# A change to a kernel

A Trainium2 kernel in raw Bass. Each change is traced through the code before it is run; then its result is given, and at the end why.

## The inputs

The reference program's inputs, by name, type and shape:

~~~text
x: float32 [128, 64, 128]
ctx_1024: float32 [128, 64, 128]
mask_BxS2_if1: int32 [128, 64]
mask_Bx1xSxS2_ik1: int32 [128, 1, 64, 64]
g_xattn: float32 [2]
g_ffn: float32 [2]
L0_xattn_Wq: float32 [128, 128]
L0_xattn_bq: float32 [128]
L0_xattn_Wk: float32 [128, 128]
L0_xattn_bk: float32 [128]
L0_xattn_Wv: float32 [128, 128]
L0_xattn_bv: float32 [128]
L0_xattn_Wo: float32 [128, 128]
L0_xattn_bo: float32 [128]
L0_ffn_gate_w: float32 [64, 128]
L0_ffn_gate_bias: float32 [64]
L0_ffn_eg_w: float32 [64, 64, 128]
L0_ffn_eu_w: float32 [64, 64, 128]
L0_ffn_ed_w: float32 [64, 128, 64]
L0_ffn_sg_w: float32 [128, 128]
L0_ffn_su_w: float32 [128, 128]
L0_ffn_sd_w: float32 [128, 128]
L1_xattn_Wq: float32 [128, 128]
L1_xattn_Wk: float32 [128, 128]
L1_xattn_Wv: float32 [128, 128]
L1_xattn_Wo: float32 [128, 128]
L1_xattn_bo: float32 [128]
L1_ffn_gate_w: float32 [8, 128]
L1_ffn_gate_up_proj: float32 [8, 1024, 128]
L1_ffn_down_proj: float32 [8, 128, 512]
~~~

## The kernel

This version passes the check below. Parts that the changes do not touch are left out, as marked.

~~~python
from contextlib import ExitStack
import numpy as np
import concourse.bass as bass
from concourse import mybir
F32 = mybir.dt.float32
F32R = mybir.dt.float32r
BF16 = mybir.dt.bfloat16
I32 = mybir.dt.int32
ACT = mybir.ActivationFunctionType
ALU = mybir.AluOpType
AX = mybir.AxisListType
P = 128
B, S, H = 128, 64, 128
# ... lines 14 to 16 left out
PAIRS = B * S // P
TILES = B * S // 512
# ... lines 19 to 23 left out
LOOK = 3
SCALES = (1.0 / float(np.sqrt(HD)), 1.0 / float(np.sqrt(H)))
EXPERTS = (64, 8)
TOP0 = 6
WEIGHTED = 32
CHUNKS = WEIGHTED + 1
# ... lines 30 to 33 left out
ROUTED = 8
DENSE = TILES - ROUTED
ROUTED_PAIRS = ROUTED * NT
SEGMENTS = ((ROUTED, ROUTED + DENSE // 2 - 1), (ROUTED + DENSE // 2, TILES - 1))
QUAD = 4
ROW_BLOCKS = ROUTED_PAIRS * TOP0 + E0
# ... lines 40 to 42 left out
QUARTER = ROUTED_PAIRS // QUARTERS
RINGS = 5
# ... lines 45 to 51 left out
def need(eng, sem, value, before=0):
    if isinstance(value, int) and value <= 0:
        return
    eng.wait_ge(sem, value + before)
class Step:
    def __init__(self, i, off, count, per=2):
        self.i, self.off, self.count, self.per = i, off, count, per
    def n(self, k=0):
        return self.i * self.per + (self.off + k)
# ... lines 61 to 68 left out
    def of_parity(self, m, k=0):
        return self.i * m + m * ((self.off + k) // 2 + 1)
    def has(self, k=0):
        return not isinstance(self.i, int) or 0 <= self.n(k) < self.count
def run_steps(eng, step, first, loop_from, loop_to, last, count):
    for p in range(first, loop_from):
# ... lines 75 to 83 left out
def build(nc, A, rotary, out):
# ... lines 85 to 90 left out
    with stack:
# ... lines 92 to 95 left out
        x_res = sb("x_res", [P, PAIRS, H])
        stats = sb("stats", [P, PAIRS, 6])
        mean = sb("mean", [P, PAIRS])
        rstd = sb("rstd", [P, PAIRS])
# ... lines 100 to 104 left out
        future = sb("future", [P, 2, S])
# ... lines 106 to 123 left out
        down = sb("down", [P, CHUNKS, P])
        w_nat = down[:, 0:4, :]
        bias_row = down[0:1, 6:8, :]
        bias_perm = down[0:1, 8:12, :].rearrange("p (a q) h -> p a q h", a=2)
# ... lines 128 to 159 left out
        x_norm = [area(H) for _ in range(2)]
# ... lines 161 to 169 left out
        keep_in = [area(2 * S).bitcast(I32).rearrange("p (b k) -> p b k", b=2) for _ in range(2)]
# ... lines 171 to 175 left out
        masked = [sb(f"masked{i}", [P, 2, S], BF16) for i in range(2)]
# ... lines 177 to 204 left out
        weight_of = cos_sin[:].rearrange("p a b s -> p (a b s)")[:, 0:ROUTED_PAIRS * TOP0]
# ... lines 206 to 279 left out
        names_attn = ["small_in", "w_turned", "bias_turned", "bias_v_kept", "attn_ready",
                      "stats_done", "cleared",
                      "x_norm", "ctx0", "ctx1", "keep0", "keep1", "turned_in", "xc_t", "projected", "v_projected", "rot_terms",
                      "rot_sum", "qk_rot", "k_blocks", "v_blocks", "masked", "qk", "row_max", "shifted", "exp",
                      "p_turned", "probs_t", "pv", "rsum", "heads_out", "heads_turned", "heads_t", "y", "x_mid",
                      "x_new"]
        names_moe = ["w_turned", "w_hi", "w_lo", "w_down", "router_in",
                     "sentinels", "stats_done",
                     "x_norm", "x_turned", "x_hi", "x_lo", "logits", "squashed", "rt", "weights_turned", "weight_t",
                     "w_stored", "wide0", "wide1", "wide2",
                     "gate_up", "silu", "gated", "hidden", "down", "y_kept", "y_turned", "x_new",
                     "chosen", "ranked", "placed", "tables", "turned_tables", "rows_filled", "rows", "sent", "weights",
# ... lines 292 to 301 left out
        names_sparse = ["w_turned", "w_hi", "w_lo", "w_down", "router_in", "stats_done",
                        "x_norm", "x_turned", "x_t", "logits", "exp", "rt", "rows",  "scattered0",
                        "scattered1", "block_in0", "block_in1", "b_turned", "x_hi", "x_lo", "gate_up", "silu",
# ... lines 305 to 307 left out
        weights_dram = [nc.dram_tensor(f"token_weights{i}", [64, 512], F32).ap() for i in range(2)]
# ... lines 309 to 313 left out
        def experts_done(eng):
            eng.wait_ge(sm[0]["x_new"], TILES)
            eng.wait_ge(sm[0]["mixed"], ROUTED_PAIRS * TOP0)
# ... lines 317 to 334 left out
        def attn_stream(eng, L, s):
# ... lines 336 to 340 left out
            def step(p):
                if p.has(1):
                    q = p.parity(1)
                    need(eng, s["turned_in"], p.n(), had["turned_in"])
# ... lines 345 to 347 left out
                need(eng, s["masked"], p.n(-1), had["masked"])
                keep = s[f"keep{p.parity()}"]
                if L == 0:
# ... lines 351 to 353 left out
                    eng.dma_start(keep_in[p.parity()].rearrange("p b k -> p (b k)"),
                                  keep0_dram[bass.ds(p.times(P), P)].partition_broadcast(P)).then_inc(keep, 16)
                else:
                    for h in range(2):
                        eng.dma_start(keep_in[p.parity()][S * h:S * h + S],
                                      keep1_dram[bass.ds(p.times(P), P), :].rearrange("(b q) k -> q b k", b=2))\
                           .then_inc(keep, 16)
            run_steps(eng, step, -1, 4, 59, PAIRS - 1, PAIRS)
        def stage_jobs(L):
            jobs = []
            if L == 0:
                for kind, w, shared in (("gate", "eg_w", "sg_w"), ("up", "eu_w", "su_w"), ("down", "ed_w", "sd_w")):
                    full, sh = A[f"L0_ffn_{w}"], A[f"L0_ffn_{shared}"]
                    for j in range(8):
                        if kind == "down":
# ... lines 369 to 373 left out
            else:
                gup, dp = A["L1_ffn_gate_up_proj"], A["L1_ffn_down_proj"]
                for kind in ("gate", "up", "down"):
                    for e in range(8):
                        if kind == "down":
# ... lines 379 to 384 left out
        def split(L, kind):
            return kind != "down"
# ... lines 387 to 389 left out
        def moe_loads(eng, L, m):
            if L == 1:
                experts_done(eng)
            E = EXPERTS[L]
# ... lines 394 to 397 left out
            for j, (src, n, kind, c) in enumerate(stage_jobs(L)):
# ... lines 399 to 401 left out
                if kind == "down" and L == 0 and n == 4:
                    dst = dst.rearrange("p c (e i) -> p (c e) i", e=2)
                elif n == 1 or (kind == "down" and L == 1):
                    dst = dst.rearrange("p c h -> p (c h)")
                eng.dma_start(dst, src).then_inc(staged[buf], 16)
        def sparse_sync(eng, m):
# ... lines 408 to 421 left out
            def finish(c):
# ... lines 423 to 428 left out
                if c.has(-2):
                    need(eng, m["x_new"], c.n(-1))
                    eng.dma_start(o_dram[:, bass.ds(c.times(2 * NT, -2), 2 * NT), :],
                                  x_res[:, bass.ds(c.times(2 * NT, -2), 2 * NT), :]).then_inc(out_done, 16)
# ... lines 433 to 435 left out
        def chunks(t, c=0):
            return t if t < ROUTED else ROUTED + (t - ROUTED) * CHUNKS + c
        def dense_sync(eng, m):
# ... lines 439 to 445 left out
            def spread_weight(t, c):
                g = (t - ROUTED) * WEIGHTED + c
                if g >= WBUFS:
                    t0, c0 = divmod(g - WBUFS, WEIGHTED)
                    need(eng, m["hidden"], chunks(ROUTED + t0, c0 + 1))
                need(eng, m["w_stored"], 32 * (t - ROUTED + 1))
                for h in range(2):
                    row = weights_dram[t % 2][2 * c + h:2 * c + h + 1, :]
                    eng.dma_start(wide_weight[g % WBUFS][INTER0 * h:INTER0 * h + INTER0, :],
                                  row.squeeze(0).partition_broadcast(INTER0)).then_inc(m[f"wide{g % WBUFS}"], 16)
# ... lines 456 to 471 left out
            for first, last in SEGMENTS:
                for t in range(first, last + 1):
                    for c in range(WBUFS if t == first and t > ROUTED else 0, WEIGHTED):
# ... lines 475 to 479 left out
                if last + 1 < TILES:
                    for c in range(WBUFS):
                        spread_weight(last + 1, c)
                    eng.wait_ge(m["sent"], 16 * ROUTED_PAIRS * TOP0)
                    run_quads(quad, QUADS + 5)
        @block.sync
        def _(sp):
            sp.dma_start(cos_sin[:], rotary).then_inc(const_dma, 16)
            attn_loads(sp, 0, sa[0])
            for c in range(4):
                sp.dma_start(x_res[:, 16 * c:16 * c + 16, :], x_dram[:, 16 * c:16 * c + 16, :]).then_inc(x_in[c], 16)
# ... lines 491 to 497 left out
        def attn_pool(eng, L, s):
# ... lines 499 to 509 left out
            def step(p):
                if p.has(-3):
                    need(eng, s["x_mid"], p.n(-2), had["x_mid"])
                    need(eng, s["k_blocks"], p.times(2, 2) if p.has(1) else 2 * PAIRS, had["k_blocks"])
                    row = x_res[:, bass.ds(p.n(-3), 1), :].squeeze(1)
                    g.tensor_tensor(row, row, bias_o[:], ALU.add).then_inc(s["x_new"], 1)
                if p.has(2):
                    par = p.parity()
                    if L == 0:
                        need(eng, s["rot_terms"], p.n(3), had["rot_terms"])
                        need(eng, s["qk_rot"], p.n(2), had["qk_rot"])
                        g.tensor_tensor(rot_sum, rot_terms[:, 0], rot_terms[:, 1], ALU.add).then_inc(s["rot_sum"], 1)
                        need(eng, s["rot_sum"], p.n(3), had["rot_sum"])
                        need(eng, s["qk"], p.n(1), had["qk"])
                        need(eng, s["k_blocks"], p.times(2, 2), had["k_blocks"])
                        g.tensor_tensor(qk_rot[par], rot_sum, bias_rot[:].rearrange("p q b s -> p q (b s)"), ALU.add)\
                         .then_inc(s["qk_rot"], 1)
                    need(eng, s["qk_rot"], p.n(3), had["qk_rot"])
                    need(eng, s["qk"], p.n(1), had["qk"])
                    need(eng, s["x_new"], p.n(-2), had["x_new"])
                    for b in range(2):
                        g.tensor_tensor(k_blocks[par][:, b],
                                        qk_rot[par][:, 1, S * b:S * b + S].unsqueeze(1).to_broadcast([P, HP, S]),
                                        half_mask[:].unsqueeze(2).to_broadcast([P, HP, S]), ALU.mult)\
                         .then_inc(s["k_blocks"], 1)
            run_steps(eng, step, -2, 4, 59, PAIRS + 2, PAIRS)
        def dense_pool(eng, m):
            g = nc.gpsimd
            eng.wait_ge(sa[0]["x_new"], PAIRS)
            eng.wait_ge(sa[0]["heads_t"], PAIRS)
            g.memset(rt_masked, ABSENT).then_inc(m["sentinels"], 1)
            g.memset(rt_group, ABSENT).then_inc(m["sentinels"], 1)
            g.memset(rt_keys, ABSENT).then_inc(m["sentinels"], 1)
            g.memset(rt_gkeys, ABSENT).then_inc(m["sentinels"], 1)
            g.memset(rows_so_far, 1.0).then_inc(m["sentinels"], 1)
            eng.wait_ge(m["rows_filled"], 16 * PAIRS)
            for n in range(ROUTED_PAIRS):
                if n % QUARTER == 0:
# ... lines 548 to 554 stand in the diff
                eng.wait_ge(m[f"q_out{r}"], 16 * QUADS // 4)
            for n in range(ROUTED_PAIRS):
                r = n % RINGS
# ... lines 558 to 563 stand in the diff
        def sparse_pool(eng, m):
            eng.wait_ge(fill_done, 16 * DENSE)
            def scatter_rows(p):
                par = p.parity()
                need(eng, m["rows"], p.times(2, 1))
                nc.gpsimd.tensor_tensor(ticks[0:1, bass.ds(p.n(PAIRS + BLOCKS), 1)], one[:], one[:], ALU.add)
                for n in range(2):
                    for k in range(TOP1):
                        eng.indirect_dma_start(rows_dram,
                                               bass.IndirectOffsetOnAxis(ap=slot_now[par][n][:, k:k + 1], axis=0),
                                               row_out[par][n][:, k, :], None).then_inc(m[f"scattered{par}"], 16)
            run_steps(eng, scatter_rows, 0, 2, PART_PAIRS // 2 - 3, PART_PAIRS // 2 - 1, PART_PAIRS // 2)
            def scatter_late(j):
                par = j.parity()
                need(eng, m["rows"], j.n(PART_PAIRS + 1))
                nc.gpsimd.tensor_tensor(ticks[0:1, bass.ds(j.n(), 1)], one[:], one[:], ALU.add)
                eng.indirect_dma_start(rows_dram, bass.IndirectOffsetOnAxis(ap=slot_now[par][0][:, 0:1], axis=0),
# ... lines 581 to 597 left out
        def _(pool):
# ... lines 599 to 602 left out
            g.memset(future[:], 1.0).then_inc(consts, 1)
# ... lines 604 to 627 left out
            g.affine_select(out=future[:], in_=future[:], compare_op=ALU.is_ge, fill=0.0, base=-1,
# ... lines 629 to 635 left out
            for h in range(2):
                rows = slice(S * h, S * h + S)
                pool.wait_ge(consts, CONSTS - 3 + h)
                g.tensor_copy(future[rows, 1 - h, :], future[rows, h, :]).then_inc(consts, 1)
# ... lines 640 to 646 left out
        RT, TABLES = 28, 14
# ... lines 648 to 668 left out
        def attn_pe(eng, L, s):
# ... lines 670 to 673 left out
            def scores_of(par):
# ... lines 675 to 677 left out
                for h, b in quarters:
                    rows = slice(S * h, S * h + S)
                    t.matmul(dst(h, b), spread[rows, 0, :], masked[par][rows, b, :].unsqueeze(1).to_broadcast([S, HP, S]),
# ... lines 681 to 686 left out
                mm.then_inc(s["qk"], 1)
            def step(p):
                par = p.parity()
                if p.has():
                    need(eng, s["k_blocks"], p.times(2, 1), had["k_blocks"])
                    need(eng, s["masked"], p.n(1), had["masked"])
# ... lines 693 to 712 left out
                if p.has(3):
                    q = p.parity(3)
                    need(eng, s["x_norm"], p.n(4), had["x_norm"])
                    need(eng, s[f"ctx{q}"], p.of_parity(16, 3), had[f"ctx{q}"])
                    need(eng, s["heads_out"], p.n(-1), had["heads_out"])
                    need(eng, s["xc_t"], p.n(3), had["xc_t"])
                    t.transpose(ps_a[:, 0:P], x_norm[q], ident[:])
                    t.transpose(ps_a[:, P:2 * P], ctx_in[q], ident[:]).then_inc(s["turned_in"], 1)
# ... lines 721 to 752 left out
        def moe_pe_setup(eng, L, m):
            t = nc.tensor
            E = EXPERTS[L]
# ... lines 756 to 768 left out
        def run_segment(slot, first, last):
            for c in range(-LOOK, 0):
                slot(first, c, last)
            for t in range(first, last + 1):
# ... lines 773 to 783 left out
        def dense_pe(eng, m):
            t_ = nc.tensor
            C, E = CHUNKS, EXPERTS[0]
# ... lines 787 to 809 left out
            def shared(t):
# ... lines 811 to 813 left out
                three_passes(shared_up_ps[:], up_hi, up_lo, WEIGHTED, t % 2).then_inc(m["gate_up"], 1)
            def shared_down(t):
                need(eng, m["hidden"], t + 1)
                need(eng, m["x_new"], t)
                for q in range(NT):
                    mm = t_.matmul(shared_y_ps[:, P * q:P * q + P], hidden[t % 2][:, P * q:P * q + P],
                                   down[:, WEIGHTED, :], start=True, stop=True)
                mm.then_inc(m["down"], 1)
# ... lines 822 to 846 left out
            def hook(t, c):
                if c == 2 and (t - 1 >= ROUTED) and t not in [first for first, _ in SEGMENTS]:
# ... lines 849 to 853 left out
                if c == 6:
                    need(eng, m["x_norm"], t + 2)
# ... lines 856 to 866 left out
            def gate_up(t, c):
                if c == 0:
                    need(eng, m["x_lo"], t + 1)
                need(eng, m["silu"], chunks(t, c - 2))
                need(eng, m["gated"], chunks(t, c - 2) - ROUTED)
                three_passes(gate_ps[c % 3], gate_hi, gate_lo, c, t % 2)
                three_passes(up_ps[c % 3], up_hi, up_lo, c, t % 2).then_inc(m["gate_up"], 1)
            def down_product(t, c):
                need(eng, m["hidden"], chunks(t, c + 1))
                if c == 0:
                    need(eng, m["y_kept"], t - ROUTED)
                t_.matmul(y_ps[:], down[:, c, :], hidden[c % HBUFS], start=(c == 0), stop=(c == C - 1))\
                  .then_inc(m["down"], 1)
            def slot(t, c, last):
                nxt = ahead(t, c, LOOK, last)
                if nxt:
                    gate_up(*nxt)
# ... lines 884 to 896 left out
            def quad(j):
# ... lines 898 to 900 left out
                if j.has():
# ... lines 902 to 905 left out
                    for b in range(QUAD):
                        first = packed[at] // E ** b % E * INTER0
                        dst = q_both_ps[j.ring(2)][:, P * b:P * b + P].rearrange("p (a i) -> p a i", a=2)
                        toks = slice(P * b, P * b + P)
                        w_hi, w_lo = [w[:, :, bass.ds(first, INTER0)] for w in (both_hi_by_expert, both_lo_by_expert)]
# ... lines 911 to 918 left out
                if j.has(-1):
                    need(eng, m["q_hidden_t"], j.n())
                    need(eng, m["q_y_kept"], j.n(-2))
                    for b in range(QUAD):
                        toks = slice(P * b, P * b + P)
                        mm = t_.matmul(q_y_ps[j.ring(2, -1)][:, toks], q_hidden_t[j.ring(2, -1)][:, b, :],
                                       down[:, bass.ds(packed[at - 1] // (2 * E ** b) % (E // 2), 1), :].squeeze(1),
# ... lines 926 to 938 left out
            for t in range(ROUTED + 1):
                need(eng, m["x_norm"], t + 1)
# ... lines 941 to 956 left out
            for first, last in SEGMENTS:
                run_segment(slot, first, last)
                if last + 1 < TILES:
                    need(eng, m["silu"], chunks(last + 1))
                    need(eng, m["gated"], chunks(last + 1) - ROUTED)
# ... lines 962 to 972 left out
        def sparse_pe(eng, m):
            t_ = nc.tensor
            def turn_and_route(t):
                par = t.parity()
                if t.has():
                    need(eng, m["x_norm"], t.n(1))
# ... lines 979 to 996 left out
            def turn_rows(j):
# ... lines 998 to 1000 left out
                need(eng, m[f"block_in{par}"], j.of_parity(16))
# ... lines 1002 to 1008 left out
            def step(j):
# ... lines 1010 to 1012 left out
                first, first_down = pair_chunks[j.off % 2]
# ... lines 1014 to 1019 left out
                if j.has(-3):
                    need(eng, m["h_t"], j.n(-2))
                    need(eng, m["y_kept"], j.n(-3))
                    for c in range(4):
                        mm = t_.matmul(ps_b[:, 0:P], b_hidden_t[j.parity(-3)][:, P * c:P * c + P],
                                       down[:, bass.ds(first_down + c, 1), :].squeeze(1),
# ... lines 1026 to 1028 left out
                if j.has():
# ... lines 1030 to 1032 left out
                    for dst, hi, lo in ((gate_ps[par], gate_hi, gate_lo), (up_ps[par], up_hi, up_lo)):
                        w_hi = hi[:, bass.ds(first, 4), :].rearrange("p c h -> p (c h)")
                        w_lo = lo[:, bass.ds(first, 4), :].rearrange("p c h -> p (c h)")
# ... lines 1036 to 1038 left out
                    mm.then_inc(m["gate_up"], 1)
# ... lines 1040 to 1051 left out
        def attn_act(eng, L, s):
# ... lines 1053 to 1055 left out
            def step(p):
# ... lines 1057 to 1068 left out
                if p.has(3):
                    need(eng, s["turned_in"], p.n(4), had["turned_in"])
                    need(eng, s["v_projected"], p.n(2), had["v_projected"])
                    a.copy(xc_t[p.parity(3)].rearrange("p a b -> p (a b)"), ps_a[:, 0:2 * P]).then_inc(s["xc_t"], 1)
                if p.has(-1):
                    need(eng, s["pv"], p.n(-1), had["pv"])
                    for half in range(2):
                        need(eng, s["p_turned"], p.times(2, -1, half + 1), had["p_turned"])
                        a.copy(probs_t[:, 4 * half:4 * half + 4].rearrange("p a b -> p (a b)"),
                               ps_t[:, 512 * half:512 * half + 512]).then_inc(s["probs_t"], 1)
                if L == 1 and p.has(2):
                    need(eng, s["projected"], p.n(3), had["projected"])
                    need(eng, s["qk"], p.n(1), had["qk"])
# ... lines 1082 to 1088 left out
        def moe_act_setup(eng, L, m):
            a = nc.scalar
            E = EXPERTS[L]
# ... lines 1092 to 1096 left out
            for j, (_, n, kind, c) in enumerate(stage_jobs(L)):
                eng.wait_ge(m["w_turned"], j + 2)
                dst = {"gate": gate_hi, "up": up_hi, "down": down}[kind]
                ins = a.copy(dst[:, c:c + n, :].rearrange("p c h -> p (c h)"), setup_ps[j % 4][:, 0:P * n])
                ins.then_inc(m["w_hi" if split(L, kind) else "w_down"], 1)
        def dense_act(eng, m):
            a = nc.scalar
            C, E = CHUNKS, EXPERTS[0]
            def keep_y(t):
                need(eng, m["down"], chunks(t, C))
                need(eng, m["y_turned"], t - ROUTED)
                a.copy(y_t, y_ps[:]).then_inc(m["y_kept"], 1)
            def split_x(t, src):
                need(eng, m["x_turned"], t + 1)
                need(eng, m["gate_up"], chunks(t - 1))
# ... lines 1112 to 1121 left out
            def slot(t, c, last):
# ... lines 1123 to 1126 left out
                nxt = ahead(t, c, LOOK, last)
                if nxt:
                    u, k = nxt
                    need(eng, m["gate_up"], chunks(u, k + 1))
                    need(eng, m["gated"], chunks(u, k - 1) - ROUTED)
# ... lines 1132 to 1157 left out
            for t in range(ROUTED + 1):
                split_x(t, turned_ps[t % 2])
                squash(t, logits_ps)
                if t < ROUTED:
                    need(eng, m["gate_up"], t + 1)
# ... lines 1163 to 1166 left out
            for first, last in SEGMENTS:
                run_segment(slot, first, last)
                keep_y(last)
                if last + 1 < TILES:
                    need(eng, m["gated"], chunks(last + 1) - ROUTED)
# ... lines 1172 to 1175 left out
        def sparse_act(eng, m):
# ... lines 1177 to 1186 left out
            def keep_rows(j):
                if j.has():
                    need(eng, m["b_turned"], j.n(1))
                    need(eng, m["gate_up"], j.n(-1))
                    a.copy(x_hi[j.parity()][:, 0:P], ps_c[:, 0:P]).then_inc(m["x_hi"], 1)
            def step(j):
                keep_rows(Step(j.i, j.off + 1, BLOCKS))
                if j.has():
                    need(eng, m["gate_up"], j.n(1))
# ... lines 1196 to 1213 left out
        def layer_norm_scales(eng, s, k):
# ... lines 1215 to 1217 left out
            v.tensor_tensor(ln_tmp[:, 0, :], me, mo, ALU.subtract).then_inc(norm_link, 1)
            v.tensor_tensor(ln_tmp[:, 1, :], qe, qo, ALU.add).then_inc(norm_link, 1)
            v.tensor_tensor(mean[:], me, mo, ALU.add).then_inc(norm_link, 1)
# ... lines 1221 to 1223 left out
            v.tensor_scalar(mean[:], mean[:], 0.5, None, ALU.mult).then_inc(norm_link, 1)
# ... lines 1225 to 1229 left out
            v.reciprocal(rstd[:], ln_tmp[:, 0, :]).then_inc(norm_link, 1)
            eng.wait_ge(norm_link, 7 * k + 7)
        def attn_dve_setup(eng, L, s):
# ... lines 1233 to 1240 left out
            if L == 0:
                for j in range(2):
                    src = ps_a[:, P * j:P * j + P].rearrange("p (h j r) -> p h r j", h=HEADS, r=2)
                    for half in range(2):
                        for ab in range(2):
                            dst = wqk[:, 2 * ab + j, :].rearrange("p (h r j) -> p h r j", h=HEADS, r=2)
                            v.tensor_copy(dst[:, :, half, :], src[:, :, (half + ab) % 2, :])
                rows = bias_row.rearrange("p q (h j r) -> p q h r j", h=HEADS, r=2)
                for ab in range(2):
                    for half in range(2):
                        dst = bias_perm[:, ab].rearrange("p q (h r j) -> p q h r j", h=HEADS, r=2)
                        for q in range(2):
                            ins = v.tensor_copy(dst[:, q, :, half, :], rows[:, q, :, (half + ab) % 2, :])
                        ins.then_inc(s["bias_turned"], 1)
# ... lines 1255 to 1282 left out
        def moe_dve_setup(eng, L, m):
            v = nc.vector
            if L == 0:
                E = EXPERTS[0]
                eng.wait_ge(consts, CONSTS)
                eng.wait_ge(m["w_hi"], 1)
                v.tensor_tensor(router_lo[:], misc_ps[:, 0:E], router_hi[:].bitcast(F32), ALU.subtract)\
                 .then_inc(m["w_lo"], 1)
            split_weights(eng, L, m)
        def split_weights(eng, L, m):
            v = nc.vector
            n_lo = 0
            for j, (_, n, kind, c) in enumerate(stage_jobs(L)):
                if not split(L, kind):
                    continue
                n_lo += 1
                eng.wait_ge(m["w_hi"], n_lo + 1)
                hi, lo = (gate_hi, gate_lo) if kind == "gate" else (up_hi, up_lo)
                v.tensor_tensor(lo[:, c:c + n, :].rearrange("p c h -> p (c h)"), setup_ps[j % 4][:, 0:P * n],
                                hi[:, c:c + n, :].bitcast(F32).rearrange("p c h -> p (c h)"), ALU.subtract)\
                 .then_inc(m["w_lo"], 1)
        def attn_dve(eng, L, s):
            had = BEFORE[L]
            v = nc.vector
            m = sm[L]
            def step(p):
                par = p.parity()
                if p.has(-3):
                    need(eng, s["y"], p.n(-2), had["y"])
                    row = x_res[:, bass.ds(p.n(-3), 1), :].squeeze(1)
                    v.tensor_tensor(row, ps_d[:, P:2 * P], row, ALU.add).then_inc(s["x_mid"], 1)
                if p.has():
                    need(eng, s["qk"], p.n(1), had["qk"])
                    v.tensor_reduce(row_max[par], ps_s[:].rearrange("p (r k) -> p r k", k=S), AX.X, ALU.max)\
                     .then_inc(s["row_max"], 1)
                if p.has(4):
                    need(eng, s["turned_in"], p.n(3), had["turned_in"])
                    v.tensor_scalar(x_norm[par], x_res[:, bass.ds(p.n(4), 1), :].squeeze(1),
                                    mean[:, bass.ds(p.n(4), 1)], rstd[:, bass.ds(p.n(4), 1)],
                                    ALU.subtract, ALU.mult).then_inc(s["x_norm"], 1)
                if p.has():
                    need(eng, s["row_max"], p.n(1), had["row_max"])
                    need(eng, s["p_turned"], p.times(2, -1), had["p_turned"])
                    v.tensor_tensor(scores[par], ps_s[:].rearrange("p (r k) -> p r k", k=S),
                                    row_max[par].unsqueeze(2).to_broadcast([P, HEADS, S]), ALU.subtract)\
                     .then_inc(s["shifted"], 1)
                if L == 0 and p.has(2):
                    need(eng, s["projected"], p.n(3), had["projected"])
                    need(eng, s["rot_sum"], p.n(2), had["rot_sum"])
                    v.tensor_tensor(rot_terms, ps_b[:].rearrange("p (a q t) -> p a q t", a=2, q=2),
                                    cos_sin[:].rearrange("p a b s -> p a (b s)").unsqueeze(2)
                                    .to_broadcast([P, 2, 2, P]), ALU.mult).then_inc(s["rot_terms"], 1)
                if p.has(-4):
                    need(eng, s["x_new"], p.n(-3), had["x_new"])
                    v.bn_stats(stats[:, bass.ds(p.n(-4), 1), :].squeeze(1),
                               x_res[:, bass.ds(p.n(-4), 1), :].squeeze(1)).then_inc(m["stats_done"], 1)
                if p.has(2):
                    need(eng, s[f"keep{par}"], p.of_parity(16 if L == 0 else 32, 2), had[f"keep{par}"])
                    need(eng, s["qk"], p.n(1), had["qk"])
                    if L == 0:
                        ins = v.scalar_tensor_tensor(masked[par][:], keep_in[par], 0.0, future[:], ALU.is_equal, ALU.max)
                    else:
                        ins = v.tensor_scalar(masked[par][:], keep_in[par], 0.0, None, ALU.is_equal)
                    ins.then_inc(s["masked"], 1)
                if p.has(-1):
                    q = p.parity(-1)
                    need(eng, s["pv"], p.n(), had["pv"])
                    need(eng, s["heads_out"], p.n(-1), had["heads_out"])
                    by_chunk = ps_a[:, 0:V_COLS * HP].rearrange("p (c v) -> p c v", v=V_COLS)
                    by_head = row_rsum.rearrange("p (c j) -> p c j", j=2)
                    v.reciprocal(by_head, by_chunk[:, :, 2 * HD:]).then_inc(s["rsum"], 1)
                    need(eng, s["rsum"], p.n(), had["rsum"])
                    need(eng, s["heads_turned"], p.n(-2), had["heads_turned"])
                    src = by_chunk[:, :, 0:2 * HD].rearrange("p c (j d) -> p c j d", j=2)
                    v.tensor_tensor(heads_out[q].rearrange("p (c j d) -> p c j d", c=HP, j=2), src,
                                    by_head.unsqueeze(3).to_broadcast([P, HP, 2, HD]), ALU.mult)\
                     .then_inc(s["heads_out"], 1)
            run_steps(eng, step, -4, 4, 59, PAIRS + 3, PAIRS)
        def dense_dve(eng, m):
            v = nc.vector
            C, E, K = CHUNKS, EXPERTS[0], TOP0
            layer_norm_scales(eng, m, 1)
            eng.wait_ge(m["sentinels"], 5)
# ... lines 1366 to 1369 left out
            def route_stages(weight):
                return [
# ... lines 1372 to 1380 left out
                    [lambda: v.tensor_scalar(rt_gsel, rt_gmark[:, :, 0:8], TAKEN, None, ALU.is_equal)],
# ... lines 1382 to 1388 left out
                    [lambda: v.scalar_tensor_tensor(weight, rt_marked[:, :, 0:E], TAKEN,
                                                    rt_masked[:, :, 0:E], ALU.is_equal, ALU.mult)],
# ... lines 1391 to 1410 left out
            def normalise(t):
                need(eng, m["x_turned"], t if t > ROUTED else 0)
                for q in range(NT):
                    n = NT * t + q
                    ins = v.tensor_scalar(xs_norm[:, n, :] if t < ROUTED else xm_norm[:, q, :], x_res[:, n, :],
                                          mean[:, n:n + 1], rstd[:, n:n + 1], ALU.subtract, ALU.mult)
                ins.then_inc(m["x_norm"], 1)
            def split_x(t, src):
                need(eng, m["x_hi"], t + 1)
                v.tensor_tensor(x_lo[t % 2][:], src, x_hi[t % 2][:].bitcast(F32), ALU.subtract)\
                 .then_inc(m["x_lo"], 1)
            def choose(t):
                need(eng, m["rt"], RT * t + done[FIRST_WEIGHT])
                need(eng, m["ranked"], t)
                v.tensor_scalar(chosen_bf.rearrange("p (q e) -> p q e", q=NT), rt_marked[:, :, 0:E], TAKEN, None,
                                ALU.is_equal).then_inc(m["chosen"], 1)
# ... lines 1427 to 1437 left out
            def shared_hidden(t):
                need(eng, m["silu"], t + 1)
                need(eng, m["gate_up"], t + 1)
                need(eng, m["down"], t - 1)
                v.tensor_tensor(hidden[t % 2], shared_up_ps[:], silu_g[t % 2], ALU.mult).then_inc(m["hidden"], 1)
            def shared_out(t):
                need(eng, m["down"], t + 1)
                rows = x_res[:, NT * t:NT * t + NT, :]
# ... lines 1446 to 1463 left out
            def find_experts():
# ... lines 1465 to 1472 left out
                v.tensor_scalar(odd_half, odd_expert, upper[:, 0:1], None, ALU.is_equal).then_inc(m["tables"], 1)
# ... lines 1474 to 1482 left out
            LINKS = QUARTER + 6
            def find_rows(i, part):
                pairs = slice(QUARTER * i, QUARTER * i + QUARTER)
                before = TABLES + LINKS * i
                def link(ins):
                    ins.then_inc(m["tables"], 1)
                if part == 0:
                    eng.wait_ge(m["tables"], before)
                    link(v.tensor_tensor(place_all[:, pairs, :], place_all[:, pairs, :],
                                         first_row.unsqueeze(1).to_broadcast([P, QUARTER, E]), ALU.add))
                elif part < 3:
                    eng.wait_ge(m["tables"], before + 1)
                    half = QUARTER // 2
                    for n in range(QUARTER * i + half * (part - 1), QUARTER * i + half * part):
                        link(v.max(keys[:, n, :], place_all[:, n, :]))
                else:
                    eng.wait_ge(m["tables"], before + QUARTER + 1)
                    link(v.tensor_scalar(at_row, keys[:, pairs, :], -1.0 - CHOSEN, None, ALU.add))
                    eng.wait_ge(m["tables"], before + QUARTER + 2)
# ... lines 1502 to 1504 left out
                    eng.wait_ge(m["tables"], before + QUARTER + 4)
                    link(v.tensor_tensor(in_block, in_block, in_quad, ALU.bitwise_or))
                    eng.wait_ge(m["tables"], before + QUARTER + 6)
                    v.tensor_tensor(row_of[:, pairs, :], in_block, quad_row, ALU.bitwise_or).then_inc(m["rows"], 1)
            def find_weight(i):
                n, k = divmod(i, TOP0)
# ... lines 1511 to 1515 left out
                v.scalar_tensor_tensor(unread[i % 2], place_all[:, n, :], keys[:, n, k:k + 1], weight_all[:, n, :],
                                       ALU.is_equal, ALU.mult, accum_out=weight_of[:, i:i + 1]).then_inc(m["weights"], 1)
            def mix(i):
                n, k = divmod(i, TOP0)
                r = n % RINGS
                if i == 0:
                    eng.wait_ge(m["weights"], ROUTED_PAIRS * TOP0 + 1)
                if k == 0:
                    eng.wait_ge(m[f"back{r}"], 16 * TOP0 * (n // RINGS + 1))
                need(eng, m["mixed"], i if k else 0)
                v.scalar_tensor_tensor(x_res[:, n, :], xs_norm[:, TOP0 * r + k, :], weight_of[:, i:i + 1], x_res[:, n, :],
                                       ALU.mult, ALU.add).then_inc(m["mixed"], 1)
                if k == TOP0 - 1:
                    eng.wait_ge(m["mixed"], i + 1)
                    v.bn_stats(stats[:, n, :], x_res[:, n, :]).then_inc(sa[1]["stats_done"], 1)
            def x_out(t):
                need(eng, m["y_turned"], t - ROUTED + 1)
                rows = x_res[:, NT * t:NT * t + NT, :]
                v.scalar_tensor_tensor(rows, misc_ps[:].rearrange("p (q h) -> p q h", q=NT), tanh_g[:, 2:3],
                                       rows, ALU.mult, ALU.add).then_inc(m["x_new"], 1)
            def x_stats(t):
                need(eng, m["x_new"], t + 1)
                for n in range(NT * t, NT * t + NT):
                    v.bn_stats(stats[:, n, :], x_res[:, n, :]).then_inc(sa[1]["stats_done"], 1)
            SENDING, MIXING = SEGMENTS[0][0], SEGMENTS[1][0]
            def hook(c, t, first_of_segment):
# ... lines 1542 to 1548 left out
                if SENDING < t < MIXING:
                    at = (t - SENDING - 1) * C + c
                    for i in range(2 * at, min(2 * at + 2, ROUTED_PAIRS * TOP0)):
                        find_weight(i)
                if t >= MIXING:
                    at = (t - MIXING) * C + c
                    for i in range(ROUTED_PAIRS * TOP0):
                        n, k = divmod(i, TOP0)
# ... lines 1557 to 1567 left out
            def gate_times_up(t, c):
                need(eng, m["silu"], chunks(t, c + 1))
                need(eng, m["gate_up"], chunks(t, c + 1))
                k = (t * C + c) % 2
                need(eng, m["hidden"], chunks(t, c - 1))
                v.tensor_tensor(gated[k], up_ps[c % 3], silu_g[k], ALU.mult).then_inc(m["gated"], 1)
            def times_weight(t, c):
                need(eng, m["gated"], chunks(t, c + 1) - ROUTED)
                need(eng, m["down"], chunks(t, c + 1 - HBUFS))
# ... lines 1577 to 1584 left out
            def slot(t, c, last):
                nxt = ahead(t, c, LOOK, last)
                if nxt:
                    gate_times_up(*nxt)
                nxt = ahead(t, c, LOOK - 1, last)
# ... lines 1590 to 1593 left out
            def split_quad(j):
                need(eng, m["q_hi"], j.n(1))
                v.tensor_tensor(x_lo[1 + j.ring(2)][:], q_turned_ps[j.ring(2)], x_hi[1 + j.ring(2)][:].bitcast(F32),
                                ALU.subtract).then_inc(m["q_lo"], 1)
            def quad(j):
# ... lines 1599 to 1610 left out
                half = odd_half[:, bass.ds(j.times(QUAD), QUAD)].unsqueeze(2).to_broadcast([P, QUAD, P])
                v.tensor_tensor(q_hidden_t[j.ring(2)], q_hidden_ps[:].rearrange("p (b s) -> p b s", b=QUAD), half,
# ... lines 1613 to 1636 left out
            eng.wait_ge(m["down"], ROUTED)
            for first, last in SEGMENTS:
                run_segment(slot, first, last)
                if last + 1 < TILES:
                    eng.wait_ge(m["weights"], ROUTED_PAIRS * TOP0)
                    v.tensor_scalar(weight_of, weight_of, tanh_g[:, 2:3], None, ALU.mult).then_inc(m["weights"], 1)
                    eng.wait_ge(m["down"], chunks(last + 1))
# ... lines 1644 to 1650 left out
        def sparse_dve(eng, m):
# ... lines 1652 to 1654 left out
            def normalise(t):
                par = t.parity()
                need(eng, m["x_turned"], t.n(-1))
                for q in range(NT):
                    n = t.times(NT, plus=q)
                    ins = v.tensor_scalar(d_x[par][:, q, :], x_res[:, bass.ds(n, 1), :].squeeze(1),
                                          mean[:, bass.ds(n, 1)], rstd[:, bass.ds(n, 1)], ALU.subtract, ALU.mult)
                ins.then_inc(m["x_norm"], 1)
            run_steps(eng, normalise, 0, 2, TILES - 3, TILES - 1, TILES)
            done = [0]
            def count(ins):
                done[0] += 1
                return ins.then_inc(m["rt"], 1)
# ... lines 1668 to 1677 left out
            count(v.tensor_tensor(prob, logits, over_experts(best), ALU.subtract))
# ... lines 1679 to 1685 left out
            for k in range(TOP1):
# ... lines 1687 to 1689 left out
                count(v.tensor_tensor(key, left, over_experts(top[k]), ALU.is_equal))
# ... lines 1691 to 1695 left out
                count(v.tensor_tensor(chosen[k], over_tokens(descend[:]), over_experts(best), ALU.is_equal))
# ... lines 1697 to 1739 left out
            ends, first = a, b
# ... lines 1741 to 1747 left out
            count(v.tensor_tensor(first, ends, held, ALU.subtract))
            all_done()
            count(v.tensor_reduce(table_e[0:1], table[0:1], AX.X, ALU.add))
            count(v.tensor_scalar(first, first, float(P), None, ALU.mult))
            count(v.tensor_tensor(place, src, ps_b[:].rearrange("p (n e) -> p n e", e=E1), ALU.subtract))
# ... lines 1753 to 1760 left out
            count(v.tensor_tensor(by_part(place), by_part(place),
                                  first.unsqueeze(2).to_broadcast([P, PARTS, PART_PAIRS, E1]), ALU.add))
# ... lines 1763 to 1777 left out
            def fill_rows(rows, slot, pair):
                v.tensor_scalar(rows[:, :, 0:H], x_res[:, bass.ds(pair, 1), :].to_broadcast([P, TOP1, H]),
                                mean[:, bass.ds(pair, 1)], rstd[:, bass.ds(pair, 1)], ALU.subtract, ALU.mult)
                v.tensor_copy(rows[:, :, H].bitcast(I32), targets[:, bass.ds(pair, 1), :].squeeze(1))
                return v.tensor_copy(slot[:], slots[:, bass.ds(pair, 1), :].squeeze(1))
            def make_rows(p):
                par = p.parity()
                need(eng, m[f"scattered{par}"], p.of_parity(32 * TOP1, -2))
# ... lines 1786 to 1788 left out
            def late_rows(j):
                par = j.parity()
                pair = j.i + (PART_PAIRS + j.off // 2)
                need(eng, m[f"scattered{par}"], j.of_parity(16, -2) + SENT_EARLY)
                v.tensor_scalar(row_out[par][0][:, 0, 0:H], x_res[:, bass.ds(pair, 1), :].squeeze(1),
                                mean[:, bass.ds(pair, 1)], rstd[:, bass.ds(pair, 1)], ALU.subtract, ALU.mult)
                v.tensor_copy(row_out[par][0][:, 0, H:H + 1].bitcast(I32), targets[:, bass.ds(pair, 1), par])
                v.tensor_copy(slot_now[par][0][:, 0:1], slots[:, bass.ds(pair, 1), par]).then_inc(m["rows"], 1)
            def split_rows(j):
                if j.has():
# ... lines 1799 to 1802 left out
                    v.tensor_tensor(x_lo[par][:, 0:P], ps_c[:, 0:P], x_hi[par][:, 0:P].bitcast(F32), ALU.subtract)\
                     .then_inc(m["x_lo"], 1)
            def step(j):
                par = j.parity()
                split_rows(Step(j.i, j.off + 1, BLOCKS))
                if j.has(-3):
                    q = j.parity(-3)
                    need(eng, m["y"], j.n(-2))
                    need(eng, m[f"y_out{q}"], j.of_parity(16, -5))
# ... lines 1812 to 1824 left out
            def mix(c):
                par = c.parity()
                need(eng, m[f"y_in{par}"], c.of_parity(16 * TOP1))
                for k in range(TOP1):
                    if k == 1:
                        need(eng, m["mixed"], c.n(1))
                    for q in range(2 * NT):
                        n = c.times(2 * NT, plus=q)
                        row = x_res[:, bass.ds(n, 1), :].squeeze(1)
                        ins = v.scalar_tensor_tensor(row, y_in[par][:, k, q, :],
                                                     share[:, k, :][:, bass.ds(n, 1)], row, ALU.mult, ALU.add)
                    ins.then_inc(m["mixed" if k == 0 else "x_new"], 1)
            run_steps(eng, mix, 0, 2, TILES // 2 - 3, TILES // 2 - 1, TILES // 2)
        def input_stats(dve):
            for c in range(4):
                dve.wait_ge(x_in[c], 16)
                for n in range(16 * c, 16 * c + 16):
                    nc.vector.bn_stats(stats[:, n, :], x_res[:, n, :]).then_inc(sa[0]["stats_done"], 1)
# ... lines 1843 to 1878 left out
~~~

## The check

Each version is built for the chip and then run in the instruction-level simulator with its race detector on. The run must end, and the outputs must be finite and agree with the reference within bounds. A version can fail by a data race, a semaphore race, a deadlock, NaN or inf, wrong values, a read of memory that it has not written, or a refusal by the build. The simulator fills memory that was never written with NaN and refuses most reads of bytes that still belong to an earlier tile.

## Change 1, to the kernel above

~~~diff
--- before.py
+++ after.py
@@ -548,7 +548,7 @@
                     eng.wait_ge(m["rows"], n // QUARTER + 1)
                 for k in range(TOP0):
                     i = TOP0 * n + k
-                    eng.wait_ge(m["down"], chunks(ROUTED, 2 * max(0, i - 8) // 3))
+                    need(eng, m["sent"], 16 * (i - 1))
                     eng.indirect_dma_start(sent_dram, bass.IndirectOffsetOnAxis(ap=row_of[:, n, k:k + 1], axis=0),
                                            xs_norm[:, n, :], None).then_inc(m["sent"], 16)
             for r in range(4):
@@ -558,6 +558,10 @@
                 if n >= RINGS:
                     eng.wait_ge(m["mixed"], TOP0 * (n - RINGS + 1))
                 for k in range(TOP0):
+                    before, row = (r, k - 2) if k > 1 else ((n - 1) % RINGS, TOP0 + k - 2)
+                    if n or k > 1:
+                        uses = n // RINGS if k > 1 else (n - 1) // RINGS
+                        eng.wait_ge(m[f"back{before}"], 16 * (TOP0 * uses + row + 1))
                     eng.indirect_dma_start(xs_norm[:, TOP0 * r + k, :], None, back_dram,
                                            bass.IndirectOffsetOnAxis(ap=row_of[:, n, k:k + 1], axis=0))\
                        .then_inc(m[f"back{r}"], 16)
~~~

### Trace

1. Hunks.
   - Hunk 1, send loop of `dense_pool`: `eng.wait_ge(m["down"], ...)` becomes `need(eng, m["sent"], 16 * (i - 1))` before each scatter of `xs_norm[:, n, :]` into `sent_dram`. It touches `down` (wait removed) and `sent` (wait added).
   - Hunk 2, gather loop: a wait on `back{before}` is added before each gather but the first two into `xs_norm[:, TOP0 * r + k, :]`. No buffer, shape or index of a transfer changes.

2. Constants. TILES = 8192/512 = 16, PAIRS = 64, so 4 pairs per tile. ROUTED_PAIRS = 8·4 = 32, TOP0 = 6, giving 192 sends. RINGS = 5.

3. Does the removed `down` wait guard data? At i = 0 its value was `chunks(8, 0)` = 8, and at i = 191 it was 8 + 2·183//3 = 130. It grows with i, unlike the data that a send reads. The sends read `xs_norm`, written by `normalise`, and `row_of`, written by the instruction that raises `m["rows"]`. The kept `eng.wait_ge(m["rows"], n // QUARTER + 1)` covers `row_of`. For `xs_norm`, DVE prints `eng.wait_ge(m["down"], ROUTED)` ahead of the segments, which depends on those normalised tiles. The hook lines calling `find_rows` are left out, so its exact place is unseen. No lost ordering shows in the printed lines.

4. Later overwrite of `xs_norm` by gathers: the sync engine waits `m["sent"]` for 16·192 = 3072 before the quads, and the pool waits all four `q_out{r}` before the first gather. This order does not depend on the removed wait.

5. Can the new waits hang? Send i = 0 asks for -16 and i = 1 for 0, both skipped by `need`. i = 2 asks for 16 with 32 issued; i = 100 asks for 1584 with 1600 issued; i = 191 asks for 3040 with 3056 issued. Each target is below what has been issued, so each is reachable.

6. The gather targets. n = 0, k = 2: `back0` ≥ 16 with 32 issued. k = 5: `back0` ≥ 64 with 80 issued. n = 1, k = 0: before = 0, row = 4, `back0` ≥ 80 with 96 issued; k = 1: `back0` ≥ 96. n = 5, k = 0: before = 4, uses = 0, `back4` ≥ 80 with 96 issued; k = 2: uses = 1, `back0` ≥ 112 with 128 issued. n = 31, k = 5: r = 1, uses = 6, `back1` ≥ 16·(36+3+1) = 640 with 656 issued. All are reachable, so no deadlock.

7. Which increments can meet the send wait? At i = 2, sends 0 and 1 are both issued and nothing waited between them. Each raises `m["sent"]` by 16, and the wait asks for 16. Sixteen can be all of send 0, or a mixture such as 10 from send 0 and 6 from send 1, or all of send 1. The Trainium skill's DMA page states that the +1 writes of a transfer come from engines finishing independently, and that two DMAs in flight sharing one semaphore let a wait for the earlier one pass on the later one's increments. Nothing printed orders send 1 after send 0: both leave the Pool queue, and issue order there is not completion order. At i = 100 the same holds between sends 98 and 99.

8. Did the kernel have such a wait before? On `sent`, the printed wait elsewhere is 3072, the complete total. On `back{r}`, `mix` asks for 16·6·(n//5+1), and the next round on that ring starts only after `mixed`, so that value is also the complete issued total. Other streams divide their semaphores the same way (`keep0`/`keep1`, `scattered{par}`, `wide{g % WBUFS}`). The new partial targets are a different kind of wait.

9. Gather waits with the same question: n = 0, k = 2 asks `back0` ≥ 16 with gathers 0 and 1 both in flight, so either can supply it. The k = 1 case for n ≥ 1 asks for full rounds (96 each) and is clean; k = 0 and k ≥ 2 are partial.

10. Do data suffer? The waits only throttle: sends read, gathers write distinct slots, and `mix` still waits for full totals. Values would therefore stay right, leaving the semaphore itself as the fault.

11. Weighing: no lost data order, no hang and no illegal operand were found. The fault met first is the wait at i = 2 on `m["sent"]`, which sends 0 and 1 can both meet; the gathers repeat it on `back{r}`. The race detector is expected to report a semaphore race. The remaining doubt is whether it treats same-queue DMA increments as ordered.

Verdict before the run: it fails with a semaphore race (chance of passing: 19 in 100).

### Result

The version failed with a semaphore race.

~~~text
SemaphoreRace: Pool (I-2046) waits for semaphore $193 m0_sent >= 16, which can be met by Pool (I-2040) (incremented it to 16) and also by Pool (I-2043) (incremented it to 32): on hardware the wait may pass after either.
~~~

## Trying a fix

Step 7 names it: the wait `m0_sent >= 16` is send 2's; I-2040 is send 0 and I-2043 send 1, unordered. Step 9 finds the same slip on `back{r}`. Waiting for the full issued total before each pair cures both and keeps two transfers in flight.

~~~diff
--- before.py
+++ after.py
@@ -549,5 +549,6 @@
                 for k in range(TOP0):
                     i = TOP0 * n + k
-                    need(eng, m["sent"], 16 * (i - 1))
+                    if i % 2 == 0:
+                        need(eng, m["sent"], 16 * i)
                     eng.indirect_dma_start(sent_dram, bass.IndirectOffsetOnAxis(ap=row_of[:, n, k:k + 1], axis=0),
                                            xs_norm[:, n, :], None).then_inc(m["sent"], 16)
@@ -559,8 +560,8 @@
                     eng.wait_ge(m["mixed"], TOP0 * (n - RINGS + 1))
                 for k in range(TOP0):
-                    before, row = (r, k - 2) if k > 1 else ((n - 1) % RINGS, TOP0 + k - 2)
-                    if n or k > 1:
-                        uses = n // RINGS if k > 1 else (n - 1) // RINGS
-                        eng.wait_ge(m[f"back{before}"], 16 * (TOP0 * uses + row + 1))
+                    if k % 2 == 0 and n + k > 0:
+                        before = r if k else (n - 1) % RINGS
+                        issued = TOP0 * (n // RINGS) + k if k else TOP0 * ((n - 1) // RINGS + 1)
+                        eng.wait_ge(m[f"back{before}"], 16 * issued)
                     eng.indirect_dma_start(xs_norm[:, TOP0 * r + k, :], None, back_dram,
                                            bass.IndirectOffsetOnAxis(ap=row_of[:, n, k:k + 1], axis=0))\
~~~

Before send 2 the wait is 32, all that sends 0 and 1 add; later sends are ordered after it. Gather waits likewise ask for 32 and 64 within a first round and 96 at its end, all already issued. No semaphore is added and no target exceeds what was issued. The remaining risk is a dependency on the removed `down` wait in left-out lines, which the first fault may have hidden. Chance of passing: 88 in 100.

The patched version passed the check.

The run confirms that waits for full issued totals before each pair pass the check, with the `down` wait still gone; the patched version was not run on a chip. The patch cures the fault and keeps the limit of two transfers in flight. It gives up the sliding overlap, since a new pair starts only after both earlier transfers have landed. The `back` hunk was not tested alone.

## Why change 1 failed

A wait for at least a count, on a semaphore that several DMAs raise, proves that the counted ones landed only if every increment it does not count is ordered after the wait or after the increments that it counts. At send 2 the wait for 16 counts send 0, and the increment of send 1 is ordered after neither. The message applies this rule, and the Trainium skill's DMA page agrees. Before the change, sends were paced by `down`, and the printed waits on `sent` and `back{r}` asked for all that had been issued.

On a chip the wait could pass before scatter 0 has landed. In the printed lines it only limits how many transfers are in flight: the sends read `xs_norm`, and the quads wait for the total. No wrong data follows from it, so the objection is likely the checker's alone; not run on a chip.

The trace in hindsight. The forecast before the first run was right, and step 7 decided it. Recounted: 16·190 = 3040 against 191·16 = 3056 issued; `back1` at n = 31, k = 5 is 16·40 = 640 against 656; the sent total is 3072. Step 3 rested partly on left-out hook lines; the patched version passes without the `down` wait, so the check found no data order that needed it. The doubt in step 11, whether same-queue DMA increments count as ordered, is settled: this checker does not order them. The second site, the `back` waits of step 9, is not reached by the message; the patched version keeps such waits only at even `k`, with full totals as their targets.

To carry over. When a wait is added on a semaphore that several DMAs raise, find the increments that its target leaves out. Each of them must be ordered after the wait or after the increments that the target counts; if one is ordered after neither, the wait does not identify which DMA has landed.
